# A change to a kernel

A Trainium2 kernel in raw Bass. Each change is traced through the code before it is run; then its result is given, and at the end why.

## The inputs

From the reference program:

~~~python
kernel_name = 'mk_early_fusion_embed_d1_tok_img768_r4_2b1ecd'
~~~

The reference program's inputs, by name, type and shape:

~~~text
x: float32 [64, 3, 224, 224]
x_txt: int32 [64, 32]
L0_tok_ln_gamma: float32 [3840]
L0_tok_ln_beta: float32 [3840]
L0_tok_W: float32 [3840, 192]
L0_tok_b: float32 [192]
L0_txt_tok_table: float32 [50257, 192]
L0_txt_pos_table: float32 [16, 192]
L0_txt_carry_W: float32 [192, 192]
L0_attn_Wqkv_w: float32 [576, 192]
L0_attn_Wqkv_b: float32 [576]
L0_attn_Wproj_w: float32 [192, 192]
L0_attn_Wproj_b: float32 [192]
L0_ffn_w1: float32 [768, 192]
L0_ffn_g1: float32 [192]
L0_ffn_w2: float32 [192, 768]
L0_ffn_g2: float32 [768]
~~~

## The kernel

This version passes the check below. Parts that the changes do not touch are left out, as marked.

~~~python
from contextlib import ExitStack
import concourse.bass as bass
from concourse import mybir
F32 = mybir.dt.float32
BF16 = mybir.dt.bfloat16
F16 = mybir.dt.float16
I32 = mybir.dt.int32
ALU = mybir.AluOpType
ACT = mybir.ActivationFunctionType
AX_X = mybir.AxisListType.X
IMAGES, CH, SIDE, PATCH = 64, 3, 224, 16
GRID = SIDE // PATCH
IMG_TOK, TXT_TOK, DIM = GRID * GRID, 32, 192
TOK = IMG_TOK + TXT_TOK
SHIFTS = 5
PATCH_DIM = PATCH * PATCH * SHIFTS * CH
HEADS, HD = 12, 16
HIDDEN = 4 * DIM
BASE = 16
ROWS_A = 8
TA = ROWS_A * GRID
TBI = IMG_TOK - TA
TB = TOK - TA
HALF = DIM // 2
GROUPS, PER = 3, 4
OFFS = PATCH // 2 + 1
LO, HI = CH * (PATCH + 2), 64 + CH * (PATCH + 2)
SK = TOK + TB
NCH = HIDDEN // 128
MAGIC16 = 1536.0
# ... lines 31 to 37 stand in the diff
PAIR = 2
STEPS = HEADS // PAIR
Q_SPAN = 32768.0
C_SEL = GROUPS * TB
# ... lines 42 to 44 left out
def build(nc, x, x_txt, gamma, beta, tok_w, tok_b, table, pos, carry, qkv_w, qkv_b,
          proj_w, proj_b, w1, g1, w2, g2, cf, cb, out):
    ctx = ExitStack()
    with ctx:
        def sb(name, shape, dt=F32):
            return ctx.enter_context(nc.sbuf_tensor(name, shape, dt))
        def sem(name):
            return ctx.enter_context(nc.semaphore(name))
        h_all = sb("h_all", [128, 2 * IMAGES * DIM])
        xpix = [sb(f"xpix{i}", [128, GRID * SIDE]) for i in range(2)]
# ... lines 55 to 62 left out
        mult, mult_root = consts[:, 256:256 + OFFS], consts[:, 256 + OFFS:256 + MULT]
# ... lines 64 to 66 left out
        sel = maskc[:, 0:C_SEL].rearrange("p (g k) -> p g k", g=GROUPS)
        tri = maskc[:, C_SEL:C_MASK]
        nmax = sb("nmax", [128, 2, 128], BF16)
        ident_b = sb("ident_b", [128, 128], BF16)
# ... lines 71 to 77 stand in the diff
        wq_pad = sb("wq_pad", [128, 2, GROUPS, 128])
        bias_q = sb("bias_q", [128, DIM])
        fold = sb("fold", [128, PER * HD], F16)
        wp_pad = sb("wp_pad", [128, GROUPS, DIM])
# ... lines 82 to 93 left out
        g1_b = sb("g1_b", [128, DIM])
        g2_b = sb("g2_b", [128, HIDDEN])
        w1t = sb("w1t", [128, 2, HIDDEN], F16)
        w2t = sb("w2t", [128, NCH, DIM], F16)
        isw = sb("isw", [128, 10])
        colsum = sb("colsum", [128, 3])
        idx = sb("idx", [128, IMAGES * TXT_TOK // 128], I32)
        ff_st = sb("ff_st", [128, 2, 48])
        gel_sum = sb("gel_sum", [128, 2, 2])
        w_step = sb("w_step", [128, 4])
        expo = sb("expo", [128, 4])
        def part(base, lo, n):
            return base[:, lo:lo + n]
        W_ALL = PATCH * DIM
        wraw = [part(h_all, i * W_ALL, W_ALL).rearrange("p (j d) -> p j d", d=DIM) for i in range(4)]
        wraw.append(wraw[0])
        wacc = part(h_all, 12288, 18 * DIM).rearrange("p (j d) -> p j d", d=DIM)
        wnat = part(h_all, 15744, 30 * DIM).rearrange("p (k d) -> p k d", d=DIM)
        w1n = part(h_all, 21504, NCH * DIM)
        w2n = part(h_all, 22656, 2 * HIDDEN)
        xsq_f = xsq[:, :, :].rearrange("p o t -> p (o t)")
        smallw = part(xsq_f, 0, 6 * DIM).rearrange("p (k d) -> p k d", d=DIM)
        carryT = part(xsq_f, 1152, 2 * DIM).rearrange("p (c k) -> p c k", c=2)
        o_f = o_sb[:, :, :].rearrange("p g k -> p (g k)")
        gam_s = part(o_f, 0, 80).rearrange("p (s j) -> p s j", s=SHIFTS)
        beta_n = part(o_f, 80, 30)
        posn = part(o_f, 110, DIM)
        posT = part(o_f, 302, 4).rearrange("p (c k) -> p c k", c=2)
        posTr = part(o_f, 306, 256).rearrange("p (c k) -> p c k", c=2)
        rden_f = rden[:, :, :].rearrange("p g k -> p (g k)")
        rowb = part(rden_f, 0, 2 * DIM)
        posr = part(rden_f, 384, DIM)
        cb_f = part(xpix[1][:, :], 0, C_MASK)
        wq16_1 = part(xpix[1][:, :], 0, 576).bitcast(F16).rearrange("p (k d) -> p k d", d=DIM)
        wq16_2 = part(xpix[1][:, :], 576, 768).bitcast(F16).rearrange("p (k d) -> p k d", d=HIDDEN)
        wrnd = part(xpix[1][:, :], 1344, 1536)
        probs_f = probs[:, :, :, :].rearrange("p a b c -> p (a b c)")
        N_G = IMAGES * TXT_TOK // 128
        gath = part(probs_f, 0, N_G * DIM).rearrange("p (g d) -> p g d", d=DIM)
        wpn = part(probs_f, N_G * DIM, 2 * GROUPS * 128).rearrange("p (c g k) -> p c g k", c=2, g=GROUPS)
# ... lines 134 to 140 stand in the diff
        v2 = part(xpix[1][:, :], 0, 4 * HIDDEN).rearrange("p (b t d) -> p b t d", b=2, t=2)
        gsq = xsq[:, :, :].rearrange("p o t -> p (o t)")[:, 0:2 * HIDDEN].rearrange("p (t d) -> p t d", t=2)
        ps = ctx.enter_context(nc.psum_tensor("ps", [128, 8, 512], F32))
        ps_tok = [ps[:, 0, 0:DIM + 1], ps[:, 0, 256:256 + DIM + 1]]
        ps_stat = ps[:, 0, 200:202]
        ps_q = ps[:, 2:4, :].rearrange("p b (s k) -> p (b s) k", s=2)[:, 0:GROUPS, 0:TOK]
        ps_o = ps_q
        def bank16(b, n, dt):
            return ps[:, b, 0:n // 2].bitcast(dt)
# ... lines 150 to 199 left out
        s_causal = sem("later_keys_cleared")
        s_o = sem("attended_ready")
        s_oc = sem("attended_copied")
        s_at = sem("attended_normalised")
# ... lines 204 to 210 stand in the diff
        f_m1 = sem("hidden_ready")
        f_g = sem("gelu_ready")
# ... lines 213 to 219 stand in the diff
        f_y = sem("rows_final")
        f_out = sem("rows_stored")
        f_vc = sem("vector_chain_ffn")
        s_apart = {eng: sem(f"waits_apart_{name}") for eng, name in ((nc.vector, "vector"), (nc.gpsimd, "pool"))}
        block = ctx.enter_context(nc.Block())
        PAIRS = IMAGES // 2
        XDMA = 10
        MXR = 3
# ... lines 228 to 234 stand in the diff
            if not (isinstance(value, int) and value <= 0):
                eng.wait_ge(s, value)
        def apart(eng):
            eng.sem_inc(s_apart[eng], 1)
        def hcols(n, tile):
            return bass.ds(n * (2 * DIM) + tile * DIM, DIM)
        @block.sync
        def _(sp):
# ... lines 243 to 279 left out
            for c in range(2):
# ... lines 281 to 284 left out
                sp.dma_start(w2n[0:HALF, c * HIDDEN:(c + 1) * HIDDEN], w2[rows, :]).then_inc(s_ffw, 16)
            sp.dma_start(rowb[0:1, 0:DIM], tok_b.rearrange("(a d) -> a d", a=1)).then_inc(s_setw, 16)
            sp.dma_start(posn[0:BASE, :], pos).then_inc(s_setw, 16)
            sp.dma_start(g1_b[:, :], g1.partition_broadcast(128)).then_inc(s_setw, 16)
            sp.dma_start(g2_b[:, :], g2.partition_broadcast(128)).then_inc(s_setw, 16)
            sp.wait_ge(s_zero, 5)
            sp.dma_start(bias_q[HALF:HALF + 1, :], qkv_b[0:DIM].rearrange("(a d) -> a d", a=1)).then_inc(s_setw, 16)
            for g in range(GROUPS):
                lo = PER * HD * g
                sp.dma_start(wq_pad[HALF:HALF + 1, 0, g, :].rearrange("p (j d) -> p j d", j=PER)[:, :, 0:HD],
                             qkv_b[lo:lo + PER * HD].rearrange("(a j d) -> a j d", a=1, j=PER)).then_inc(s_setw, 16)
# ... lines 296 to 299 left out
            def load_pixels(n, par):
                buf = xpix[par][:, :].rearrange("p (h w) -> p h w", h=GRID)
                rows = x[bass.ds(n, 1)].rearrange("a c (h i) w -> (a c) i h w", i=PATCH)
                for first, col in ((0, 0), (64, 1)):
                    for c in range(CH):
                        sp.dma_start(buf[first + PATCH * c:first + PATCH * (c + 1), :, 0:SIDE - col],
                                     rows[c][:, :, col:]).then_inc(s_x[par], 16)
                    sp.dma_start(buf[first + 48:first + 51, 1:GRID, 0:SIDE - col],
                                 rows[:, PATCH - 1, 0:GRID - 1, col:]).then_inc(s_x[par], 16)
                    sp.dma_start(buf[first + 51:first + 54, 0:GRID - 1, 0:SIDE - col],
                                 rows[:, 0, 1:GRID, col:]).then_inc(s_x[par], 16)
            sp.wait_ge(s_pad, 3)
            load_pixels(0, 0)
            sp.wait_ge(s_vset, V_SETUP)
# ... lines 314 to 340 left out
            def step_images(n, par, old=True, load=True):
                if old:
                    turn_denominators(n)
                if load:
                    next_pixels(n + 3, par)
# ... lines 346 to 353 left out
            with sp.Fori(0, IMAGES) as n:
                sp.wait_ge(f_y, n + 1)
                for tile, (lo, hi) in enumerate(((0, TA), (TA, TOK))):
                    sp.dma_start(out[bass.ds(n, 1), lo:hi, :].rearrange("a t d -> (a t) d"),
                                 y[0:hi - lo, tile, :]).then_inc(f_out, 16)
            sp.wait_ge(f_out, 32 * IMAGES)
# ... lines 360 to 362 left out
        def _(pool):
# ... lines 364 to 368 left out
            for g in range(N_G):
                nc.gpsimd.indirect_dma_start(out=gath[:, g, :], out_offset=None, in_=table,
                                             in_offset=bass.IndirectOffsetOnAxis(ap=idx[:, g:g + 1], axis=0)
                                             ).then_inc(s_gath, 16)
            def sides(m, par, count):
                pool.wait_ge(s_x[par], 16 * XDMA * count)
                edge = [t.rearrange("p (h w) -> p h w", h=GRID) for t in (side[par][:, :], xpix[par][:, :])]
                src = edge[1][:, :, PATCH - 1:SIDE - 1:PATCH]
                after(pool, s_lrstd, m - 1)
                apart(pool)
                nc.gpsimd.tensor_copy(edge[0][0:LO, :, 1:GRID], src[0:LO]).then_inc(s_side, 1)
                pool.wait_ge(s_side, 2 * m + 1)
                apart(pool)
                nc.gpsimd.tensor_copy(edge[0][64:HI, :, 0:GRID - 1], src[64:HI]).then_inc(s_side, 1)
                pool.wait_ge(s_side, 2 * m + 2)
            def add_squares(m):
                pool.wait_ge(s_sq, m + 1)
                after(pool, s_stat, m)
                for k, (out_, a, b) in enumerate(((xsq[0:HI, 0:4, :], xsq[0:HI, 0:4, :], xsq[0:HI, 4:8, :]),
# ... lines 388 to 390 left out
                    nc.gpsimd.tensor_tensor(out_, a, b, ALU.add).then_inc(s_ssq, 1)
                    pool.wait_ge(s_ssq, 4 * m + k + 1)
            def patch_roots(m):
                pool.wait_ge(s_fvar, m + 1)
                nc.gpsimd.tensor_tensor(front_st[:, 8:10], front_st[:, 6:8], expo[:, 0:2],
                                        ALU.pow).then_inc(s_frstd, 1)
            def norm_roots(m):
# ... lines 398 to 403 stand in the diff
                    pool.wait_ge(s_p, STEPS * n + 2 * g + e + 1)
                    apart(pool)
                    both = probs[0:TB, g, 2 * e:2 * e + 2, 0:2 * TB].rearrange("p j (a k) -> p j a k", a=2)
# ... lines 407 to 409 left out
            pool.wait_ge(s_gath, 16 * N_G)
            sides(0, 0, 1)
            pool.wait_ge(s_tset, T_SETUP)
# ... lines 413 to 421 stand in the diff
                    sides(n + 3, par, count)
                if old:
                    clear_later(n, 1)
                if newer:
                    norm_roots(n + 2)
                if old:
# ... lines 428 to 437 stand in the diff
            step_images(IMAGES - 4, 1, PAIRS)
# ... lines 439 to 474 stand in the diff
            steps = [0]
            def step(ins):
                steps[0] += 1
                ins.then_inc(s_vset, 1)
                dve.wait_ge(s_vset, steps[0])
# ... lines 480 to 482 left out
            step(V.memset(expo[:, :], -0.5))
            step(V.memset(front_st[:, :], 1.0))
            step(V.memset(ln_st[:, :], 1.0))
            step(V.memset(ff_st[:, :, :], 1.0))
            step(V.memset(gel_sum[:, :, :], 1.0))
            step(V.memset(xnT[HALF:HALF + 1, :, :], 1.0))
            step(V.memset(vaug[:, :, :, :], 1.0))
# ... lines 490 to 495 stand in the diff
            step(V.tensor_copy(ident_h[:, :], ident))
            step(V.tensor_copy(w_eff[:, :, DIM:DIM + 1], mult.unsqueeze(2)))
            IN = CH * PATCH
            dve.wait_ge(s_gam, 16 * N_GAM)
            for s, rows, at in ((0, IN, 1), (3, LO, 1), (4, LO, 1), (1, IN, 0), (2, IN, 2)):
# ... lines 501 to 503 left out
                else:
                    dve.wait_ge(s_wsrc[s], 16 * W_LOADS[s])
                    gam = gam_s[0:rows, s, :].unsqueeze(2).to_broadcast([rows, PATCH, DIM])
                    step(V.tensor_tensor(acc if s == 0 else wraw[s][0:rows], wraw[s][0:rows], gam, ALU.mult))
                if s == 0:
                    dve.sem_inc(s_w0, 1)
                else:
                    step(V.tensor_tensor(acc, acc, wraw[s][0:rows], ALU.add))
# ... lines 512 to 516 left out
            dve.sem_inc(s_weff, 1)
# ... lines 518 to 581 left out
            bias = wq_pad[HALF:HALF + 1, 0].rearrange("p g (j e d) -> p (g j) e d", j=PER, e=2)
# ... lines 583 to 585 left out
            links = [0, None]
            def link(ins):
                links[0] += 1
                ins.then_inc(s_vc, 1)
                dve.wait_ge(s_vc, links[1] + links[0])
            def front(m, sums_read, rows_done, before_norm):
# ... lines 592 to 602 left out
                V.tensor_scalar(front_st[:, 6:8], front_st[:, 4:6], EPS_LN, None, ALU.max).then_inc(s_fvar, 1)
# ... lines 604 to 623 left out
                V.tensor_scalar(ln_st[:, 16:18], ln_st[:, 13:16:2], EPS_LN, None, ALU.add).then_inc(s_lvar, 1)
# ... lines 625 to 632 left out
                assert links[0] == V_FRONT, links[0]
            def split_queries(m, b):
                dve.wait_ge(s_q, m + 1)
                V.scalar_tensor_tensor(q_mix[b][:, :, :], q_hi[b][:, :, :], low_rows, ps_q, ALU.mult,
                                       ALU.add).then_inc(s_mix, 1)
                V.tensor_tensor(q_lo[b][:, :, :], ps_q, q_hi[b][:, :, :], ALU.subtract).then_inc(s_lo, 1)
            def maxima(n, r):
                t, g0, g1 = S1_ROUNDS[r]
                k = (TA, TOK)[t]
                if r == 0:
                    after(dve, s_mt, n)
                dve.wait_ge(s_s1, MXR * n + r + 1)
                dst = nmax[0:TB, t, :].rearrange("p (j s) -> p j s", j=PER)[:, :, g0:g1]
                src = ps[0:TB, 4:4 + PER, 0:(g1 - g0) * k].rearrange("p b (g k) -> p b g k", k=k)
                V.tensor_reduce(dst, src, AX_X, ALU.max, negate=True).then_inc(s_mx, 1)
            def invert(n):
                dve.wait_ge(s_den, 16 * PER * (n + 1))
                V.reciprocal(den_inv[:, :], den[:, :]).then_inc(s_rc, 1)
            def normalise(n):
                dve.wait_ge(s_sh, 16 * PER * (n + 1))
                after(dve, s_z, n)
                V.tensor_tensor(aT[:, :, :], o_sb[:, :, :], rden[:, :, :], ALU.mult).then_inc(s_at, 1)
            def add_attention(n):
                dve.wait_ge(s_z, n + 1)
                for tile, P in enumerate((TA, TB)):
# ... lines 658 to 663 stand in the diff
                        normalise(n - 1)
                def split():
                    if new:
                        split_queries(n + 1, b)
                def add():
                    if prev:
                        add_attention(n - 1)
                if newer:
                    links[:] = [0, (n + 2) * V_FRONT]
                    front(n + 2, weigh, split, add)
                else:
                    weigh()
                    split()
                    add()
                if new:
                    maxima(n + 1, 0)
                    maxima(n + 1, 1)
                if old:
# ... lines 682 to 687 stand in the diff
            step_images(0, 1, prev=False)
            step_images(1, 0)
            with dve.Fori(1, PAIRS - 2) as t:
                for par in range(2):
                    step_images(2 * t + par, 1 - par)
            step_images(IMAGES - 4, 1)
            step_images(IMAGES - 3, 0)
# ... lines 695 to 769 stand in the diff
            ffn_step(1, 1, last_=False)
            ffn_step(2, 0, last_=False)
            ffn_step(3, 1)
            with dve.Fori(2, PAIRS - 1) as t:
                for b in range(2):
# ... lines 775 to 781 stand in the diff
        def _(act):
            A = nc.scalar.activation
            def edge_squares(m, par, count):
                act.wait_ge(s_x[par], 16 * XDMA * count)
                after(act, s_ssq, 4 * m)
                act.wait_ge(s_side, 2 * (m + 1))
                pixels = xpix[par][0:HI, :].rearrange("p (t m e) -> p e m t", m=8, e=2)[:, 0]
                for o in (0, 7):
                    A(xsq[0:HI, o, :], pixels[:, o, :], ACT.Square, scale=mult_root[0:HI, o:o + 1])
                A(xsq[0:HI, 8, :], side[par][0:HI, :], ACT.Square, scale=mult_root[0:HI, 8:9])
            def inner_squares(m, par):
                pixels = xpix[par][0:HI, :].rearrange("p (t m e) -> p e m t", m=8, e=2)[:, 0]
                A(xsq[0:HI, 1:7, :], pixels[:, 1:7, :], ACT.Square, scale=mult_root[0:HI, 1:2]).then_inc(s_sq, 1)
            def exps(n, g):
                act.wait_ge(s_s2, GROUPS * n + g + 1)
                after(act, s_o, GROUPS * n)
                for e in range(2):
                    A(probs[0:TB, g, 2 * e:2 * e + 2, :], ps[0:TB, 4 + 2 * e:6 + 2 * e, 0:SK], ACT.Exp,
                      scale=isw[0:TB, 7:8]).then_inc(s_p, 1)
            def copy_turned(m):
                act.wait_ge(s_xt, m + 1)
                after(act, s_qp, m)
                A(xnT[0:HALF, :, :], ps[0:HALF, 1, 0:2 * TOK].rearrange("p (c k) -> p c k", c=2),
                  ACT.Copy).then_inc(s_xts, 1)
            def copy_attended(n, lo, hi):
                act.wait_ge(s_o, GROUPS * n + hi)
                after(act, s_at, n)
                A(o_sb[:, lo:hi, :], ps_o[:, lo:hi, :], ACT.Copy).then_inc(s_oc, 1)
            def high_queries(m, b):
                act.wait_ge(s_qp, m + 1)
                A(q_hi[b][:, :, :], ps_q, ACT.Copy).then_inc(s_q, 1)
            def copy_values(m):
                act.wait_ge(s_vp, m + 1)
                after(act, s_o, GROUPS * m)
                A(vaug[0:TB, :, :, 0:HD],
                  ps[0:TB, 1, :].rearrange("p (t d) -> p t d", t=2)[:, :, 0:DIM]
                  .rearrange("p t (h d) -> p t h d", d=HD), ACT.Copy, scale=isw[0:TB, 8:9]).then_inc(s_v, 1)
            def copy_maxima(m):
                act.wait_ge(s_mt, m + 1)
                after(act, s_s2, GROUPS * m)
                A(aux[:, :], bank16(1, SK, BF16), ACT.Copy).then_inc(s_aux, 1)
            def step_images(n, b, par, count, old=True, new=True, newer=True, newest=True):
                if old:
                    exps(n, 0)
                if new:
                    high_queries(n + 1, b)
                if old:
                    exps(n, 1)
                    exps(n, 2)
                if old:
                    copy_attended(n, 0, 2)
                if newest:
                    edge_squares(n + 3, par, count)
                if old:
                    copy_attended(n, 2, 3)
                if newer:
                    copy_turned(n + 2)
                if newest:
                    inner_squares(n + 3, par)
                if new:
                    copy_values(n + 1)
                    copy_maxima(n + 1)
            act.wait_ge(s_gam, 16 * N_GAM)
            for s in (1, 2):
                act.wait_ge(s_wsrc[s], 16 * W_LOADS[s])
                for j in range(PATCH):
                    last = A(wraw[s][0:CH * PATCH, j, :], wraw[s][0:CH * PATCH, j, :], ACT.Copy,
                             scale=gam_s[0:CH * PATCH, s, j:j + 1])
# ... lines 850 to 852 left out
            spare = ps[:, 1:4, :].rearrange("p b k -> p (b k)")
            A(spare[:, 0:NCH * DIM], w1n, ACT.Abs, accum_out=colsum[:, 0:1]).then_inc(s_abs, 1)
            act.wait_ge(s_abs, 1)
            A(spare[0:HALF, 0:2 * HIDDEN], w2n[0:HALF], ACT.Abs, accum_out=colsum[0:HALF, 1:2]).then_inc(s_abs, 1)
            act.wait_ge(s_vset, V_SETUP)
            edge_squares(0, 0, 1)
            inner_squares(0, 0)
            step_images(-2, 1, 1, 1, old=False, new=False)
            step_images(-1, 0, 0, 2, old=False)
            step_images(0, 1, 1, 2)
            step_images(1, 0, 0, 3)
            with act.Fori(1, PAIRS - 2) as t:
                for par in range(2):
                    step_images(2 * t + par, 1 - par, 1 - par, t + 2 + par)
            step_images(IMAGES - 4, 1, 1, PAIRS)
# ... lines 868 to 882 stand in the diff
                    act.wait_ge(f_t1, m + 1)
                    after(act, f_m1, 2 * m)
                    for tile, P in enumerate((TA, TB)):
                        src = bank16(0, 4 * TB, F16).rearrange("p (t c k) -> p t c k", t=2, c=2)
# ... lines 887 to 901 stand in the diff
                    for tile, P in enumerate((TA, TB)):
                        src = bank16(6 + tile, NCH * TB, F16).rearrange("p (c k) -> p c k", c=NCH)
# ... lines 904 to 914 stand in the diff
            ffn_step(1, 1)
            ffn_step(2, 0)
            ffn_step(3, 1)
            with act.Fori(2, PAIRS - 1) as t:
# ... lines 919 to 924 left out
        def _(pe):
            MM, TR = nc.tensor.matmul, nc.tensor.transpose
            def patches(m, par, count, first, end):
                if first == 0:
                    pe.wait_ge(s_x[par], 16 * XDMA * count)
                    pe.wait_ge(s_side, 2 * (m + 1))
                    after(pe, s_tokrd, m)
                for i in range(first, end):
                    tile, o = i // OFFS, i % OFFS
                    lo, P = ((0, TA), (TA, TBI))[tile]
                    if o < 8:
                        src = xpix[par][0:HI, :].rearrange("p (t k) -> p t k", k=PATCH)[:, lo:lo + P, 2 * o]
                    else:
                        src = side[par][0:HI, lo:lo + P]
                    last = MM(ps_tok[tile][0:P, :], src, w_eff[0:HI, o, :], start=(o == 0), stop=(o == OFFS - 1))
                if end == 2 * OFFS:
# ... lines 941 to 946 left out
            pe.wait_ge(s_vset, READY1)
            MM(ps[:, 7, 0:3], ones[:, :], colsum[:, :], start=True, stop=True).then_inc(s_tset, 1)
# ... lines 949 to 954 left out
            for g in range(GROUPS):
                for r in range(2):
                    lo = (g % 2) * DIM + r * HALF
# ... lines 958 to 961 left out
            pe.wait_ge(s_vset, READY2)
# ... lines 963 to 968 left out
            pe.wait_ge(s_vset, READY2 + 8)
            for k in range(NCH):
                dst = bank16(6 + k // 3, 3 * DIM, F16)
                for r in range(2):
                    lo = (k % 3) * DIM + r * HALF
# ... lines 974 to 976 left out
            pe.wait_ge(s_vset, READY2 + 1)
# ... lines 978 to 980 left out
            pe.wait_ge(s_vset, READY2 + 6)
            for c in range(2):
                MM(ps[:, 4, 0:DIM], posTr[0:HALF, c, :], carryT[0:HALF, c, :], start=(c == 0), stop=False)
            MM(ps[:, 4, 0:DIM], rev, posn[0:BASE, :], start=False, stop=True).then_inc(s_tset, 1)
            pe.wait_ge(s_vset, READY2 + 12)
            MM(ps[:, 5, 0:DIM], ones[0:1, :], rowb[0:1, 0:DIM], start=True, stop=True).then_inc(s_tset, 1)
            pe.wait_ge(s_vset, V_SETUP)
# ... lines 988 to 993 left out
            def turn(n):
                pe.wait_ge(s_xn, n + 1)
                after(pe, s_h2, n - 2)
                for c in range(2):
                    for tile, P in enumerate((TA, TB)):
                        lo = c * TOK + tile * TA
# ... lines 1000 to 1010 left out
            def token_values(n, b, newer):
# ... lines 1012 to 1014 left out
                else:
                    pe.wait_ge(s_h2, n - 1)
# ... lines 1017 to 1022 left out
            def score_round(n, b, r):
# ... lines 1024 to 1029 left out
                lo, hi, k, first = (0, TB, TA, 0) if t == 0 else (TA, TOK, TOK, TA)
# ... lines 1031 to 1084 left out
            def step_images(n, b, par, count, prev=True, old=True, new=True, newer=True, newest=True):
                def part_of_patches(first, end):
                    if newest:
                        patches(n + 3, par, count, first, end)
                if old:
                    scores(n, 1 - b, 0)
                if newer:
                    square_turn(n + 2)
                if new:
                    queries(n + 1)
                if old:
                    scores(n, 1 - b, 1)
                if prev:
                    project(n - 1)
                if old:
                    scores(n, 1 - b, 2)
                    values(n, 0, new)
                    values(n, 1, new)
                part_of_patches(0, P1)
                if new:
                    score_round(n + 1, b, 0)
                if old:
                    values(n, 2, new)
                if newer:
                    turn(n + 2)
                part_of_patches(P1, P2)
                if new:
                    score_round(n + 1, b, 1)
                    token_values(n + 1, b, newer)
                part_of_patches(P2, P3)
                if new:
                    score_round(n + 1, b, 2)
                part_of_patches(P3, P4)
                if new:
                    turn_maxima(n + 1)
                part_of_patches(P4, 2 * OFFS)
# ... lines 1121 to 1124 left out
            with pe.Fori(1, PAIRS - 2) as t:
                for par in range(2):
                    step_images(2 * t + par, 1 - par, 1 - par, t + 2 + par)
            step_images(IMAGES - 4, 1, 1, PAIRS)
            step_images(IMAGES - 3, 0, 0, None, newest=False)
            step_images(IMAGES - 2, 1, 1, None, newer=False, newest=False)
            step_images(IMAGES - 1, 0, 0, None, new=False, newer=False, newest=False)
            step_images(IMAGES, 1, 1, None, old=False, new=False, newer=False, newest=False)
            def turn_first(n):
                pe.wait_ge(f_q1, n + 1)
                after(pe, f_t1s, n)
                dst = bank16(0, 4 * TB, F16).rearrange("p (t c k) -> p t c k", t=2, c=2)
                for tile, P in enumerate((TA, TB)):
                    for c in range(2):
                        last = TR(dst[0:HALF, tile, c, 0:P], q1[0:P, tile, c * HALF:(c + 1) * HALF],
                                  ident_h[0:P, 0:P])
                last.then_inc(f_t1, 1)
            def ffn_first(n):
                pe.wait_ge(f_t1s, n + 1)
                for tile, P in enumerate((TA, TB)):
                    if tile == 0:
                        after(pe, f_g, 2 * n)
                    for half in range(2):
                        for c in range(2):
                            last = MM(ps[0:P, 2 + 2 * tile + half, 0:HIDDEN // 2], q1T[0:HALF, tile, c, 0:P],
                                      w1t[0:HALF, c, half * (HIDDEN // 2):(half + 1) * (HIDDEN // 2)],
# ... lines 1151 to 1159 stand in the diff
                last.then_inc(f_t2, 1)
            def ffn_second(n):
                pe.wait_ge(f_t2s, n + 1)
                after(pe, f_y, n)
                for tile, P in enumerate((TA, TB)):
                    for c in range(NCH):
                        last = MM(ps[0:P, 1, tile * 256:tile * 256 + DIM], q2T[:, tile, c, 0:P], w2t[:, c, :],
                                  start=(c == 0), stop=(c == NCH - 1))
                last.then_inc(f_m2, 1)
            def ffn_step(i, new=True, mid=True, last_=True):
                if new:
                    turn_first(i + 1)
                if last_:
                    ffn_second(i - 2)
                if new:
                    ffn_first(i + 1)
                if mid:
                    turn_second(i - 1)
            pe.wait_ge(s_h2, IMAGES)
            ffn_step(-1, mid=False, last_=False)
            ffn_step(0, mid=False, last_=False)
            ffn_step(1, last_=False)
            ffn_step(2)
            ffn_step(3)
            with pe.Fori(2, PAIRS - 1) as t:
# ... lines 1185 to 1190 left out
def shape_constants():
# ... lines 1192 to 1197 left out
    count = np.zeros((LO, 18), np.float32)
# ... lines 1199 to 1205 left out
    mult = np.zeros((128, OFFS), np.float32)
# ... lines 1207 to 1240 left out
~~~

## The check

Each version is built for the chip and then run in the instruction-level simulator with its race detector on. The run must end, and the outputs must be finite and agree with the reference within bounds. A version can fail by a data race, a semaphore race, a deadlock, NaN or inf, wrong values, a read of memory that it has not written, or a refusal by the build. The simulator fills memory that was never written with NaN and refuses most reads of bytes that still belong to an earlier tile. The race detector takes semaphore waits and drains, with what follows from them, as order. Queue order serves between TensorE's matmuls and transposes, except in the row-tile case below; on another engine it does not order a compute instruction's write after an earlier compute instruction's read, whatever the distance. It also counts as data races, when nothing orders them, two engines on one PSUM bank and 32-partition quadrant, reads included; two matmuls from different row tiles of one tiling mode into one bank and quadrant; and two Pool instructions in which different Q7 cores both read or both write the same 16 partitions, the cores being counted from each operand's start partition. A wait on an engine's compute instruction covers its earlier compute instructions. Most reads of SBUF or PSUM bytes last written under another tensor's name are refused, padding included.

## Change 1, to the kernel above

~~~diff
--- before.py
+++ after.py
@@ -31,7 +31,7 @@
 MAGIC32 = 12582912.0
 NEG = -4.0e10
 EPS_LN, EPS_RMS = 1e-5, 1e-6
-READY1, READY2 = 36, 52
+READY1, READY2 = 39, 55
 N_W = HIDDEN * DIM
 MULT = 2 * OFFS
 C_F32 = 128 + 128 + MULT + 128 + 1
@@ -71,7 +71,13 @@
         ident_h = sb("ident_h", [128, 128], F16)
         ones = sb("ones", [128, 128])
         front_st = sb("front_st", [128, 16])
-        ln_st = sb("ln_st", [128, 32])
+        ln_st = sb("ln_st", [128, 40])
+        mean2 = sb("mean2", [128, IMAGES * 2])
+        rms = sb("rms", [128, IMAGES * 2])
+        peak = sb("peak", [128, IMAGES * 2])
+        inv_peak = sb("inv_peak", [128, IMAGES * 2])
+        step1 = sb("step1", [128, IMAGES * 2])
+        scale1 = sb("scale1", [128, IMAGES * 2])
         tok_t = sb("tok_t", [128, 2, DIM])
         xn = sb("xn", [128, 2, DIM])
         xnT = sb("xnT", [128, 2, TOK])
@@ -134,7 +140,7 @@
         gel = part(probs_f, 0, 4 * HIDDEN).rearrange("p (b t d) -> p b t d", b=2, t=2)
         q2 = part(probs_f, 4 * HIDDEN, HIDDEN).bitcast(F16).rearrange("p (t d) -> p t d", t=2)
         y = part(xpix[0][:, :], 0, 2 * DIM).rearrange("p (t d) -> p t d", t=2)
-        v1 = part(xpix[0][:, :], 384, 2 * DIM).rearrange("p (t d) -> p t d", t=2)
+        v1 = sb("v1", [128, 2, DIM])
         q1 = part(xpix[0][:, :], 768, DIM).bitcast(F16).rearrange("p (t d) -> p t d", t=2)
         q1T = part(xpix[0][:, :], 960, 2 * TB).bitcast(F16).rearrange("p (t c k) -> p t c k", t=2, c=2)
         q2T = part(xpix[0][:, :], 1192, NCH * TB).bitcast(F16).rearrange("p (t c k) -> p t c k", t=2, c=NCH)
@@ -204,7 +210,13 @@
         s_z = sem("projection_ready")
         s_h2 = sem("attention_added")
         f_var = sem("mean_squares_ready")
+        s_mean2 = sem("ln2_chain")
+        s_var2 = sem("ln2_variance_ready")
+        s_rms = sem("ln2_roots_ready")
+        s_peak = sem("first_peaks_ready")
         f_r1 = sem("inverse_roots_ready")
+        f_sc1 = sem("first_scales_ready")
+        f_v1 = sem("rows_centred")
         f_q1 = sem("first_quantised")
         f_t1 = sem("first_transposed")
         f_t1s = sem("first_transposed_copied")
@@ -213,7 +225,7 @@
         f_ssq = sem("gelu_squares_summed")
         f_sc = sem("quantiser_scales_ready")
         f_v2 = sem("gelu_weighted")
-        f_q2 = sem("second_quantised")
+        f_q2 = [sem(f"second_quantised{i}") for i in range(2)]
         f_t2 = sem("second_transposed")
         f_t2s = sem("second_transposed_copied")
         f_m2 = sem("ffn_ready")
@@ -228,7 +240,7 @@
         OCS = 2
         V_FRONT = 5
         COLSUM = 11
-        V_SETUP, T_SETUP = 69, 9
+        V_SETUP, T_SETUP = 72, 9
         W_LOADS = [3, 3, 3, 6, 6]
         S1_ROUNDS = [(0, 0, 3), (1, 0, 2), (1, 2, 3)]
         def after(eng, s, value):
@@ -398,6 +410,10 @@
                 pool.wait_ge(s_lvar, m + 1)
                 nc.gpsimd.tensor_tensor(ln_st[:, 18:20], ln_st[:, 16:18], expo[:, 0:2],
                                         ALU.pow).then_inc(s_lrstd, 1)
+            def row_roots(m):
+                pool.wait_ge(s_var2, m + 1)
+                nc.gpsimd.tensor_tensor(rms[:, bass.ds(m * 2, 2)], ln_st[:, 32:34], expo[:, 0:2],
+                                        ALU.pow).then_inc(s_rms, 1)
             zero = pool.to_reg(0.0)
             def clear_later(n, g):
                 for e in range(2):
@@ -413,9 +429,11 @@
             nc.gpsimd.memset(xpix[1][:, :], 0.0).then_inc(s_pad, 1)
             pool.wait_ge(s_pad, 4)
             add_squares(0)
-            def step_images(n, par, count, old=True, newer=True, newest=True):
+            def step_images(n, par, count, prev=True, old=True, newer=True, newest=True):
                 if newer:
                     patch_roots(n + 2)
+                if prev:
+                    row_roots(n - 2)
                 if old:
                     clear_later(n, 0)
                 if newest:
@@ -428,10 +446,10 @@
                     clear_later(n, 2)
                 if newest:
                     add_squares(n + 3)
-            step_images(-2, 1, 1, old=False)
-            step_images(-1, 0, 2, old=False)
-            step_images(0, 1, 2)
-            step_images(1, 0, 3)
+            step_images(-2, 1, 1, prev=False, old=False)
+            step_images(-1, 0, 2, prev=False, old=False)
+            step_images(0, 1, 2, prev=False)
+            step_images(1, 0, 3, prev=False)
             with pool.Fori(1, PAIRS - 2) as t:
                 for par in range(2):
                     step_images(2 * t + par, 1 - par, t + 2 + par)
@@ -439,36 +457,34 @@
             step_images(IMAGES - 3, 0, None, newest=False)
             step_images(IMAGES - 2, 1, None, newer=False, newest=False)
             step_images(IMAGES - 1, 0, None, newer=False, newest=False)
-            def ffn_step(i, b, new=True, mid=True):
-                if new or mid:
-                    pool.wait_ge(f_var, i + 2)
-                    nc.gpsimd.tensor_tensor(ff_st[:, b, 20:24], ff_st[:, b, 16:20], expo[:, 0:4],
-                                            ALU.pow).then_inc(f_r1, 1)
-                if not (isinstance(i, int) and (i < 0 or i >= IMAGES)):
-                    after(pool, f_q2, i - 1)
-                    for tile, P in enumerate((TA, TB)):
-                        pool.wait_ge(f_g, 2 * i + tile + 1)
-                        if tile == 0:
-                            pool.wait_ge(f_r1, i + 2)
-                        else:
-                            pool.wait_ge(f_v2, 2 * i + 1)
-                        for lo in range(0, HIDDEN, HIDDEN // 4):
-                            cols = slice(lo, lo + HIDDEN // 4)
-                            last = nc.gpsimd.tensor_tensor(v2[0:P, b, tile, cols], gel[0:P, b, tile, cols],
-                                                           g2_b[0:P, cols], ALU.mult)
-                        last.then_inc(f_v2, 1)
-                    pool.wait_ge(f_v2, 2 * i + 2)
-            ffn_step(-1, 1, mid=False)
-            ffn_step(0, 0, mid=False)
-            ffn_step(1, 1)
-            ffn_step(2, 0)
-            ffn_step(3, 1)
-            with pool.Fori(2, PAIRS - 1) as t:
+            row_roots(IMAGES - 2)
+            row_roots(IMAGES - 1)
+            def weight(n, b):
+                after(pool, f_q2[0], n - 1)
+                after(pool, f_q2[1], n - 1)
+                for tile, P in enumerate((TA, TB)):
+                    pool.wait_ge(f_g, 2 * n + tile + 1)
+                    for lo in range(0, HIDDEN, HIDDEN // 4):
+                        cols = slice(lo, lo + HIDDEN // 4)
+                        last = nc.gpsimd.tensor_tensor(v2[0:P, b, tile, cols], gel[0:P, b, tile, cols],
+                                                       g2_b[0:P, cols], ALU.mult)
+                    last.then_inc(f_v2, 1)
+            def gelu_roots(n, b):
+                pool.wait_ge(f_ssq, 2 * n + 2)
+                apart(pool)
+                nc.gpsimd.tensor_scalar(ff_st[:, b, 18:20], gel_sum[:, b, :], EPS_RMS, None,
+                                        ALU.add).then_inc(f_var, 1)
+                pool.wait_ge(f_var, n + 1)
+                nc.gpsimd.tensor_tensor(ff_st[:, b, 20:22], ff_st[:, b, 18:20], expo[:, 0:2],
+                                        ALU.pow).then_inc(f_r1, 1)
+            weight(0, 0)
+            gelu_roots(0, 0)
+            weight(1, 1)
+            gelu_roots(1, 1)
+            with pool.Fori(1, PAIRS) as t:
                 for b in range(2):
-                    ffn_step(2 * t + b, b)
-            ffn_step(IMAGES - 2, 0)
-            ffn_step(IMAGES - 1, 1, new=False)
-            ffn_step(IMAGES, 0, new=False)
+                    weight(2 * t + b, b)
+                    gelu_roots(2 * t + b, b)
         @block.vector
         def _(dve):
             V = nc.vector
@@ -490,6 +506,8 @@
             step(V.memset(colsum[:, :], 0.0))
             assert steps[0] == COLSUM
             step(V.memset(nmax[:, :, :], 0.0))
+            for filled in (mean2, rms, peak):
+                step(V.memset(filled[:, :], 1.0))
             dve.wait_ge(s_const, 32)
             step(V.tensor_copy(maskc[:, :], cb_f))
             step(V.tensor_copy(ident_b[:, :], ident))
@@ -658,6 +676,32 @@
                     rows = h_all[0:P, hcols(n, tile)]
                     last = V.tensor_tensor(rows, ps[0:P, 1, tile * 256:tile * 256 + DIM], rows, ALU.add)
                 last.then_inc(s_h2, 1)
+            def measure(n):
+                def chain(ins, k):
+                    ins.then_inc(s_mean2, 1)
+                    dve.wait_ge(s_mean2, n * 3 + k)
+                dve.wait_ge(s_h2, n + 1)
+                apart(dve)
+                for tile, P in enumerate((TA, TB)):
+                    last = V.bn_stats(ln_st[0:P, 20 + 6 * tile:26 + 6 * tile], h_all[0:P, hcols(n, tile)])
+                chain(last, 1)
+                apart(dve)
+                for tile, P in enumerate((TA, TB)):
+                    last = V.bn_aggr(ln_st[0:P, 34 + 2 * tile:36 + 2 * tile], ln_st[0:P, 20 + 6 * tile:26 + 6 * tile])
+                chain(last, 2)
+                after(dve, s_rms, n)
+                V.tensor_scalar(ln_st[:, 32:34], ln_st[:, 35:38:2], 1.0 + EPS_RMS,
+                                EPS_LN * EPS_RMS, ALU.mult, ALU.add).then_inc(s_var2, 1)
+                V.tensor_copy(mean2[:, bass.ds(n * 2, 2)], ln_st[:, 34:38:2])
+                for tile, P in enumerate((TA, TB)):
+                    last = V.scalar_tensor_tensor(v1[0:P, tile, :], h_all[0:P, hcols(n, tile)],
+                                                  ln_st[0:P, 34 + 2 * tile:35 + 2 * tile], g1_b[0:P, :],
+                                                  ALU.subtract, ALU.mult)
+                chain(last, 3)
+                for tile, P in enumerate((TA, TB)):
+                    last = V.tensor_reduce(peak[0:P, bass.ds(n * 2 + tile, 1)], v1[0:P, tile, :], AX_X, ALU.max,
+                                           apply_absolute_value=True)
+                last.then_inc(s_peak, 1)
             def step_images(n, b, prev=True, old=True, new=True, newer=True):
                 def weigh():
                     if prev:
@@ -682,6 +726,8 @@
                     invert(n)
                 if new:
                     maxima(n + 1, 2)
+                if prev:
+                    measure(n - 1)
             dve.wait_ge(s_text, 64)
             step_images(-2, 1, prev=False, old=False, new=False)
             step_images(-1, 0, prev=False, old=False)
@@ -695,75 +741,78 @@
             step_images(IMAGES - 2, 1, newer=False)
             step_images(IMAGES - 1, 0, new=False, newer=False)
             step_images(IMAGES, 1, old=False, new=False, newer=False)
-            F_LINKS = 6 + 1
+            links[:] = [0, IMAGES * V_FRONT]
+            dve.wait_ge(s_peak, IMAGES)
+            dve.wait_ge(s_rms, IMAGES)
+            link(V.tensor_tensor(peak[:, :], rms[:, :], peak[:, :], ALU.mult))
+            link(V.tensor_scalar(peak[:, :], peak[:, :], 1e-5, None, ALU.max))
+            link(V.reciprocal(inv_peak[:, :], peak[:, :]))
+            V.tensor_scalar(step1[:, :], peak[:, :], isw[:, 4:5], None, ALU.mult)
+            link(V.scalar_tensor_tensor(scale1[:, :], inv_peak[:, :], 127.0, rms[:, :], ALU.mult, ALU.mult))
+            dve.sem_inc(f_sc1, 1)
+            F_LINKS = 4
             flinks = [0, None]
             def flink(ins):
                 flinks[0] += 1
                 ins.then_inc(f_vc, 1)
                 dve.wait_ge(f_vc, flinks[1] + flinks[0])
-            def ffn_step(i, b, new=True, mid=True, last_=True, skipped=0):
-                m, j, st = i + 1, i - 1, ff_st[:, b, :]
-                flinks[:] = [0, (i + 1) * F_LINKS - skipped]
-                if new or mid:
-                    after(dve, f_g, 2 * i)
-                    after(dve, f_q2, i - 2)
-                if new:
-                    apart(dve)
-                    for tile, P in enumerate((TA, TB)):
-                        ins = V.bn_stats(st[0:P, 6 * tile:6 * tile + 6], h_all[0:P, hcols(m, tile)])
-                    flink(ins)
-                    apart(dve)
-                    for tile, P in enumerate((TA, TB)):
-                        ins = V.bn_aggr(st[0:P, 12 + 2 * tile:14 + 2 * tile], st[0:P, 6 * tile:6 * tile + 6])
-                    flink(ins)
-                    ins = V.tensor_scalar(st[:, 16:18], st[:, 13:16:2], 1.0 + EPS_RMS, EPS_LN * EPS_RMS,
-                                          ALU.mult, ALU.add)
+            def centre(n):
+                after(dve, f_q1, n)
+                for tile, P in enumerate((TA, TB)):
+                    ins = V.scalar_tensor_tensor(v1[0:P, tile, :], h_all[0:P, hcols(n, tile)],
+                                                 mean2[0:P, bass.ds(n * 2 + tile, 1)], g1_b[0:P, :],
+                                                 ALU.subtract, ALU.mult)
+                ins.then_inc(f_v1, 1)
+            def quantise_first(n):
+                dve.wait_ge(f_v1, n + 1)
+                after(dve, f_t1, n)
+                for tile, P in enumerate((TA, TB)):
+                    ins = V.tensor_scalar(q1[0:P, tile, :], v1[0:P, tile, :], scale1[0:P, bass.ds(n * 2 + tile, 1)],
+                                          MAGIC16, ALU.mult, ALU.add)
+                ins.then_inc(f_q1, 1)
+            def final(n, b):
+                dve.wait_ge(f_m2, n + 1)
+                after(dve, f_out, 32 * n)
+                for tile, P in enumerate((TA, TB)):
+                    end = V.scalar_tensor_tensor(y[0:P, tile, :], ps[0:P, 1, tile * 256:tile * 256 + DIM],
+                                                 ff_st[0:P, b, 42 + tile:43 + tile], h_all[0:P, hcols(n, tile)],
+                                                 ALU.mult, ALU.add)
+                end.then_inc(f_y, 1)
+            def peaks(n, b):
+                dve.wait_ge(f_v2, 2 * n + 2)
+                for tile, P in enumerate((TA, TB)):
+                    ins = V.tensor_reduce(ff_st[0:P, b, 26 + tile:27 + tile], v2[0:P, b, tile, :], AX_X, ALU.max,
+                                          apply_absolute_value=True)
+                flinks[:] = [0, n * F_LINKS]
+                flink(ins)
+            def second_scales(n, b):
+                st = ff_st[:, b, :]
+                after(dve, f_q2[0], n - 1)
+                dve.wait_ge(f_r1, n + 1)
+                flink(V.tensor_tensor(st[:, 28:30], st[:, 20:22], st[:, 26:28], ALU.mult))
+                flink(V.tensor_scalar(st[:, 28:30], st[:, 28:30], 1e-5, None, ALU.max))
+                flink(V.reciprocal(st[:, 32:34], st[:, 28:30]))
+                assert flinks[0] == F_LINKS
+                V.scalar_tensor_tensor(st[:, 38:40], st[:, 32:34], 127.0, st[:, 20:22],
+                                       ALU.mult, ALU.mult).then_inc(f_sc, 1)
+                V.tensor_scalar(st[:, 42:44], st[:, 28:30], isw[:, 5:6], None, ALU.mult)
+            def quantise_second(n, b):
+                dve.wait_ge(f_sc, n + 1)
+                after(dve, f_t2, n)
+                V.tensor_scalar(q2[0:TB, 1, :], v2[0:TB, b, 1, :], ff_st[0:TB, b, 39:40], MAGIC16, ALU.mult,
+                                ALU.add).then_inc(f_q2[1], 1)
+            def ffn_step(i, b, new=True, mid=True, last_=True):
+                if new:
+                    centre(i + 1)
+                if last_:
+                    final(i - 3, b)
                 if mid:
-                    dve.wait_ge(f_ssq, 2 * j + 2)
-                    ins = V.tensor_scalar(st[:, 18:20], gel_sum[:, 1 - b, :], 1.0 / HIDDEN, EPS_RMS, ALU.mult,
-                                          ALU.add)
-                if new or mid:
-                    ins.then_inc(f_var, 1)
-                if new:
-                    for tile, P in enumerate((TA, TB)):
-                        ins = V.scalar_tensor_tensor(v1[0:P, tile, :], h_all[0:P, hcols(m, tile)],
-                                                     st[0:P, 12 + 2 * tile:13 + 2 * tile], g1_b[0:P, :],
-                                                     ALU.subtract, ALU.mult)
-                    flink(ins)
-                    for tile, P in enumerate((TA, TB)):
-                        ins = V.tensor_reduce(st[0:P, 24 + tile:25 + tile], v1[0:P, tile, :], AX_X, ALU.max,
-                                              apply_absolute_value=True)
-                if last_:
-                    o = i - 3
-                    dve.wait_ge(f_m2, o + 1)
-                    after(dve, f_out, 32 * o)
-                    for tile, P in enumerate((TA, TB)):
-                        end = V.scalar_tensor_tensor(y[0:P, tile, :], ps[0:P, 1, tile * 256:tile * 256 + DIM],
-                                                     st[0:P, 42 + tile:43 + tile], h_all[0:P, hcols(o, tile)],
-                                                     ALU.mult, ALU.add)
-                    end.then_inc(f_y, 1)
+                    peaks(i - 1, 1 - b)
+                if new:
+                    quantise_first(i + 1)
                 if mid:
-                    dve.wait_ge(f_v2, 2 * j + 2)
-                    for tile, P in enumerate((TA, TB)):
-                        ins = V.tensor_reduce(st[0:P, 26 + tile:27 + tile], v2[0:P, 1 - b, tile, :], AX_X,
-                                              ALU.max, apply_absolute_value=True)
-                if new or mid:
-                    flink(ins)
-                    dve.wait_ge(f_r1, i + 2)
-                    flink(V.tensor_tensor(st[:, 28:32], st[:, 20:24], st[:, 24:28], ALU.mult))
-                    flink(V.tensor_scalar(st[:, 28:32], st[:, 28:32], 1e-5, None, ALU.max))
-                    flink(V.reciprocal(st[:, 32:36], st[:, 28:32]))
-                    V.tensor_tensor(st[:, 40:44], st[:, 28:32], w_step[:, :], ALU.mult)
-                    V.scalar_tensor_tensor(st[:, 36:40], st[:, 32:36], 127.0, st[:, 20:24],
-                                           ALU.mult, ALU.mult).then_inc(f_sc, 1)
-                if new:
-                    assert flinks[0] == F_LINKS
-                    dve.wait_ge(f_sc, i + 2)
-                    after(dve, f_t1, m)
-                    for tile, P in enumerate((TA, TB)):
-                        ins = V.tensor_scalar(q1[0:P, tile, :], v1[0:P, tile, :], st[0:P, 36 + tile:37 + tile],
-                                              MAGIC16, ALU.mult, ALU.add)
-                    ins.then_inc(f_q1, 1)
+                    second_scales(i - 1, 1 - b)
+                    quantise_second(i - 1, 1 - b)
             dve.wait_ge(s_h2, IMAGES)
             ffn_step(-1, 1, mid=False, last_=False)
             ffn_step(0, 0, mid=False, last_=False)
@@ -775,7 +824,7 @@
                     ffn_step(2 * t + b, b)
             ffn_step(IMAGES - 2, 0)
             ffn_step(IMAGES - 1, 1, new=False)
-            ffn_step(IMAGES, 0, new=False, skipped=3)
+            ffn_step(IMAGES, 0, new=False)
             ffn_step(IMAGES + 1, 1, new=False, mid=False)
             ffn_step(IMAGES + 2, 0, new=False, mid=False)
         @block.scalar
@@ -868,15 +917,11 @@
             step_images(IMAGES - 3, 0, 0, None, newest=False)
             step_images(IMAGES - 2, 1, 1, None, newer=False, newest=False)
             step_images(IMAGES - 1, 0, 0, None, new=False, newer=False, newest=False)
-            def quantise(i, b, tile):
-                P = (TA, TB)[tile]
-                if tile == 0:
-                    act.wait_ge(f_sc, i + 2)
-                    after(act, f_t2, i - 1)
-                ins = A(q2[0:P, tile, :], v2[0:P, 1 - b, tile, :], ACT.Copy, bias=MAGIC16,
-                        scale=ff_st[0:P, b, 38 + tile:39 + tile])
-                if tile == 1:
-                    ins.then_inc(f_q2, 1)
+            def quantise(n, b):
+                act.wait_ge(f_sc, n + 1)
+                after(act, f_t2, n)
+                A(q2[0:TA, 0, :], v2[0:TA, b, 0, :], ACT.Copy, bias=MAGIC16,
+                  scale=ff_st[0:TA, b, 38:39]).then_inc(f_q2[0], 1)
             def ffn_step(i, b, new=True, mid=True):
                 m, j = i + 1, i - 1
                 if new:
@@ -887,15 +932,14 @@
                         ins = A(q1T[0:HALF, tile, :, 0:P], src[0:HALF, tile, :, 0:P], ACT.Copy, bias=-MAGIC16)
                     ins.then_inc(f_t1s, 1)
                 if mid:
-                    quantise(i, b, 0)
-                    quantise(i, b, 1)
+                    quantise(j, 1 - b)
                 if new:
                     after(act, f_v2, 2 * m - 2)
                     for tile, P in enumerate((TA, TB)):
                         act.wait_ge(f_m1, 2 * m + tile + 1)
                         A(gel[0:P, 1 - b, tile, :].rearrange("p (c d) -> p c d", c=2),
                           ps[0:P, 2 + 2 * tile:4 + 2 * tile, 0:HIDDEN // 2], ACT.Gelu,
-                          scale=ff_st[0:P, b, 40 + tile:41 + tile]).then_inc(f_g, 1)
+                          scale=step1[0:P, bass.ds(m * 2 + tile, 1)]).then_inc(f_g, 1)
                 if mid:
                     act.wait_ge(f_t2, j + 1)
                     after(act, f_m2, j)
@@ -904,11 +948,12 @@
                         ins = A(q2T[:, tile, :, 0:P], src[:, :, 0:P], ACT.Copy, bias=-MAGIC16)
                     ins.then_inc(f_t2s, 1)
                 if new:
-                    after(act, f_var, m - 1)
+                    after(act, f_r1, m - 1)
                     for tile, P in enumerate((TA, TB)):
                         act.wait_ge(f_g, 2 * m + tile + 1)
-                        A(gsq[0:P, tile, :], gel[0:P, 1 - b, tile, :], ACT.Square,
+                        A(gsq[0:P, tile, :], gel[0:P, 1 - b, tile, :], ACT.Square, scale=HIDDEN ** -0.5,
                           accum_out=gel_sum[0:P, 1 - b, tile:tile + 1]).then_inc(f_ssq, 1)
+            act.wait_ge(f_sc1, 1)
             act.wait_ge(s_h2, IMAGES)
             ffn_step(-1, 1, mid=False)
             ffn_step(0, 0, mid=False)
@@ -1151,9 +1196,9 @@
                                       start=(c == 0), stop=(c == 1))
                     last.then_inc(f_m1, 1)
             def turn_second(n):
-                pe.wait_ge(f_q2, n + 1)
                 after(pe, f_t2s, n)
                 for tile, P in enumerate((TA, TB)):
+                    pe.wait_ge(f_q2[tile], n + 1)
                     dst = bank16(6 + tile, NCH * TB, F16).rearrange("p (c k) -> p c k", c=NCH)
                     for c in range(NCH):
                         last = TR(dst[:, c, 0:P], q2[0:P, tile, 128 * c:128 * c + 128], ident_h[0:P, 0:P])
~~~

### Trace

1. The hunks, in order:
 - READY1, READY2 and V_SETUP each rise by 3.
 - ln_st widens to 40 columns. New SBUF tensors are mean2, rms, peak, inv_peak, step1 and scale1 (128 columns each). v1 becomes its own tensor, no longer inside xpix[0].
 - New semaphores are s_mean2, s_var2, s_rms, s_peak, f_sc1 and f_v1; f_q2 becomes a pair.
 - Pool gains row_roots in the image loop, and its FFN part becomes weight and gelu_roots.
 - Vector gains three fills, measure(n-1), a batched scale block, and a new ffn_step of centre, final, peaks, quantise_first, second_scales and quantise_second.
 - Scalar quantises tile 0 only, takes Gelu's scale from step1, and scales its Square by HIDDEN ** -0.5.
 - TensorE turn_second waits per tile on f_q2[tile].

2. Setup counts. The three `step(V.memset(filled[:, :], 1.0))` come after the COLSUM assert and before the READY1 copies, so all three constants move by 3. Growth is 32 + 6*512 + 1536 = 4640 bytes per partition; the total cannot be formed from the printed lines.

3. measure columns. bn_stats writes 20:26 and 26:32; bn_aggr writes 34:36 and 36:38. `35:38:2` reads 35 and 37 (variances), `34:38:2` reads 34 and 36 (means). Rows past TA=112 or TB=116 hold the 1.0 fill. What front does with columns 20 to 31 is in lines left out.

4. Is v1 rewritten in measure(n+1) while the peak reduce of n still reads it? No wait on s_peak stands there, but chain(…, 1) in measure(n+1) waits on a bn_stats issued after that reduce, and such a wait covers earlier Vector instructions. Pool's read of 32:34 is held by `after(dve, s_rms, n)`. Closed.

5. Does row_roots deadlock? Pool step 2 calls row_roots(0) and waits s_var2 >= 1, from measure(0) at the end of Vector step 1. A middle step n waits on Vector step n-1; patch_roots(n+2) ahead of it already needs Vector step n. The two calls after the loop serve images 62 and 63. No cycle.

6. Batched block. `links[:] = [0, IMAGES * V_FRONT]` gives base 320, and the links wait 321 to 324. step1 is written between links 3 and 4, so link 4 covers it before `dve.sem_inc(f_sc1, 1)`. Scalar waits f_sc1. peak and rms are guarded by s_peak and s_rms reaching 64. That isw columns 4 and 5 replace w_step rests on lines left out.

7. Pool FFN. weight(n, b) has b = n mod 2. It overwrites the v2 slot of image n-2 after both f_q2 reach n-1; the Vector half follows peaks on its own engine, so its completion covers that read. gelu_roots waits f_ssq, then f_var before pow. All operands start at partition 0, so each Q7 core keeps its own 16 partitions. ff_st[b, 20:22] of image n-2 was read before f_sc n-1, which Scalar awaited before the squares of n. The loop covers images 2 to 63.

8. Scalar. gel for m waits f_v2 >= 2m-2, that is, both tiles of m-2. gel_sum waits f_r1 >= m-1. Square with scale HIDDEN ** -0.5 sums to the mean, and EPS_RMS is added on Pool. quantise(j, 1 - b) reads v2 and ff_st column 38 in slot j mod 2. These agree.

9. Which slot of ff_st does final read? Calls are ffn_step(1, 1), (2, 0), (3, 1), so b = i mod 2. `second_scales(i - 1, 1 - b)` writes columns 42:44 in slot 1 - b, the parity of image i-1. `final(i - 3, b)` reads `ff_st[0:P, b, 42 + tile:43 + tile]`, but image i-3 has parity 1 - b. The removed code indexed ff_st by step, where slot b at step i held image i-3; the new code indexes it by image.
 - Step 1, b=1: second_scales(0, 0) writes slot 0.
 - Step 2, b=0: second_scales(1, 1) writes slot 1.
 - Step 3, b=1: final(0, 1) reads slot 1, image 1's scale.
 - A middle step, i=20, b=0: final(17, 0) reads slot 0, image 18's scale.
 - Last, i=66, b=0: final(63, 0) reads slot 0, image 62's scale.
 So every image takes another image's output scale.

10. Is that moved read ordered after its write? The writer, `V.tensor_scalar(st[:, 42:44], ...)`, has no then_inc and is issued after the instruction that increments f_sc. Vector's following lines for i=2 then 3:
 - quantise_second(1, 1): `dve.wait_ge(f_sc, n + 1)` waits 2, met by the scalar_tensor_tensor ahead of the writer, so it does not cover it. `after(dve, f_t2, 1)` concerns image 0.
 - centre(4): `after(dve, f_q1, 4)` is met by quantise_first(3), issued in step 2 before second_scales.
 - final(0, 1): `dve.wait_ge(f_m2, 1)` comes from ffn_second(0), which TensorE issues in step 2 before turn_second(1). Its chain holds f_t2s for image 0, and nothing of f_q2[1] for image 1. The f_out wait is absent at n=0.
 No wait on the writer, or on anything after it, stands before the read. With the image's own slot, written one step earlier, the flink waits would lie between. The Trainium skill's Vector page says that the DRAIN after every DVE op does not make a same-engine read-after-write safe; the check counts waits and drains as order, with queue order serving TensorE only.

11. At a later step, i=20, f_out >= 32*17 follows f_y of image 16, issued in step 19 before second_scales(18, 0). It does not cover the writer either. The gap recurs in every step up to i=65. At i=66 the slot was written in step 63 and waits intervene, leaving only the wrong value.

12. Remaining places. q1, guarded by f_v1 and f_t1, holds. turn_second's tile 0 waits f_q2[0] and tile 1 f_q2[1]. q2's rewrites wait f_t2 >= n on both engines.

13. Forecast. Two effects come from `final(i - 3, b)`: an unordered same-engine read after write on ff_st columns 42:44, present from step 3 on every schedule, and scales of the neighbouring image, which would show only in the compared outputs. The race is met first while the run is still going, so a data race is forecast, with wrong values as the next candidate.

Verdict before the run: it fails with a data race (chance of passing: 4 in 100).

### Result

The version failed with a data race.

~~~text
RaceCondition: Single-core race (core 0)
READ(ff_st) without proper synchronization with prior op WRITE(ff_st) which is DVE instruction #2476, but this READ is only synchronized with DVE instructions through #2475.
Prior Instruction I-2023 : DVE TensorScalarPtr out=[dt.float32@ff_st_set+90:[[96, 128], [1, 2]]] in=[dt.float32@ff_st_set+76:[[96, 128], [1, 2]], dt.float32@isw_set+5:[[10, 128], [1, 1]]] op0=AluOpType.mult reverse0=False op1=AluOpType.bypass reverse1=False apply_transpose=False is_tensor_scalar_addr=False is_scalar_tensor_tensor=False is_tensor_tensor_scan=False negate_second_output=False 
Current Instruction I-2031 : DVE TensorScalarPtr wait:S[ffn_ready]>=1 out=[dt.float32@xpix0_set:[[3136, 112], [1, 192]]] in=[dt.float32@ps_set+512:[[4096, 112], [1, 192]], dt.float32@ff_st_set+90:[[96, 112], [1, 1]], dt.float32@h_all_set:[[24576, 112], [1, 192]]] op0=AluOpType.mult reverse0=False op1=AluOpType.add reverse1=False apply_transpose=False is_tensor_scalar_addr=False is_scalar_tensor_tensor=True is_tensor_tensor_scan=False negate_second_output=False 
~~~

## Trying a fix

Steps 9 and 10 found it: I-2023, DVE #2476, is `second_scales(1, 1)` writing ff_st 90:92, which is slot 1, columns 42:44. I-2031 is `final(0, 1)` reading column 90, synchronised only through #2475. Image i-3 has parity 1 - b, so the call needs that slot.

~~~diff
--- before.py
+++ after.py
@@ -806,5 +806,5 @@
                     centre(i + 1)
                 if last_:
-                    final(i - 3, b)
+                    final(i - 3, 1 - b)
                 if mid:
                     peaks(i - 1, 1 - b)
~~~

Slot 1 - b was written by `second_scales(i - 3, ...)` in step i-2. The f_m2 wait in `final` reaches back through f_t2s, f_t2 and f_q2[1] to an instruction after that write. Its next overwrite, in the same step, follows the flink wait of `peaks`, which covers the read; at i=65 and 66 nothing overwrites. No count or space changes. The remaining risk is wrong values that the race hid, such as isw columns 4 and 5. Chance of passing: 91 in 100.

The patched version passed the check.

The run confirms that reading slot 1 - b ends the race and gives values within bounds; the patched version was not run on a chip. The one-line patch cures the fault, since the program now takes each image's own scale. No wait, overlap or part of the change is given up. The forecast's isw worry, which rested on left-out lines, did not come true in the check. The printed code shows no other reader to mend.

## Why change 1 failed

The deciding rule, from the check, is that Vector queue order does not order a read after a write; a wait or a drain must cover the writer. Before the change each step with `new` or `mid` wrote all of columns 40:44 in slot `b` ahead of its f_sc increment, and `final` read that slot two steps later, for every image but the last with the flink waits of the step between.

By the code a chip is harmed: every image takes another's scale. A stale read itself is less certain, since the Trainium skill's Vector page says that one intervening op removes it, and several intervene here.

The trace in hindsight. The forecast was right. Steps 9 and 10 decided it, and both hold. Steps 3 and 6 rested partly on left-out lines (front's use of ln_st, the isw columns). The failing run stopped at the race, on the very read of the wrong slot that step 9 names, before any output was compared; the patched version does not read that slot, because of `final(i - 3, 1 - b)`.

To carry over. When a double-buffered statistic moves from indexing by step to indexing by image, recompute the slot parity at every reader, and check that some wait or drain before each reader covers the write of that very slot, particularly when the writer itself raises no semaphore.
